# A change to a kernel

A Trainium2 kernel in raw Bass. Each change is traced through the code before it is run; then its result is given, and at the end why.

## The inputs

From the reference program:

~~~python
kernel_name = 'mk_conv_attn_hybrid_d2_conv_nchw128_c48a10'
~~~

The reference program's inputs, by name, type and shape:

~~~text
x: float32 [4, 128, 64, 64]
L0_conv_norm_w: float32 [128]
L0_conv_norm_b: float32 [128]
L0_conv_Wq: float32 [128, 128]
L0_conv_bq: float32 [128]
L0_conv_Wk: float32 [128, 128]
L0_conv_bk: float32 [128]
L0_conv_Wv: float32 [128, 128]
L0_conv_bv: float32 [128]
L0_conv_Wo: float32 [128, 128]
L0_conv_bo: float32 [128]
L1_attn_W_kv: float32 [2048, 128]
L1_attn_q_proj: float32 [8, 128]
L1_ffn_router_w: float32 [128, 8]
L1_ffn_router_b: float32 [8]
L1_ffn_expert_w: float32 [8, 128, 128]
L1_ffn_expert_b: float32 [8, 128]
~~~

## The kernel

This version passes the check below. Parts that the changes do not touch are left out, as marked.

~~~python
from contextlib import ExitStack
import concourse.bass as bass
from concourse import mybir
F32 = mybir.dt.float32
F32R = mybir.dt.float32r
ALU = mybir.AluOpType
ACT = mybir.ActivationFunctionType
AX = mybir.AxisListType
ds = bass.ds
C = 128
BANK = 512
QB = 256
QT = QB // C
GROUPS = 32
EPS = 1e-5
def softmax_attention(nc, x, norm_w, norm_b, Wq, bq, Wk, bk, Wv, bv, Wo, bo, t_dram):
    B, _, H, W = x.shape
    N = H * W
    NB = N // QB
    KT = N // C
# ... lines 21 to 24 left out
    XW = N // XCH
# ... lines 26 to 30 left out
    RING = 4
    x_v = x.rearrange("b c h w -> b c (h w)")
    with ExitStack() as ctx:
        def sb(name, shape, dt=F32):
            return ctx.enter_context(nc.sbuf_tensor(name, shape, dt))
        def sem(name):
            return ctx.enter_context(nc.semaphore(name))
# ... lines 38 to 46 left out
        ident, gavg = sb("ident", [C, C]), sb("gavg", [C, C])
# ... lines 48 to 64 left out
        pt_ps = ctx.enter_context(nc.psum_tensor("pt_ps", [C, RING, 2, QB], F32))
        om_ps = ctx.enter_context(nc.psum_tensor("om_ps", [C, 2, BANK], F32))
        w_in, x_in, t_out = sem("w_in"), sem("x_in"), sem("t_out")
        const_a, const_b = sem("const_a"), sem("const_b")
        wt_pe, wt_cp, wp_pe, wp_cp = sem("wt_pe"), sem("wt_cp"), sem("wp_pe"), sem("wp_cp")
        bn_done, gn_step, gn_tmp = sem("bn_done"), sem("gn_step"), sem("gn_tmp")
        gn_pe, gn_ln, gn_rs = sem("gn_pe"), sem("gn_ln"), sem("gn_rs")
        h_done = sem("h_done")
        kp_pe, k_h, k_l = sem("kp_pe"), sem("k_h"), sem("k_l")
        vp_pe, v_h, v_l = sem("vp_pe"), sem("v_h"), sem("v_l")
        q_pe, q_h, q_l = sem("q_pe"), sem("q_h"), sem("q_l")
        sc_pe, sc_cp, mx_done = sem("sc_pe"), sem("sc_cp"), sem("mx_done")
        exp_done = sem("exp_done")
        tr_pe, p_hi, p_lo, pv_pe = sem("tr_pe"), sem("p_hi"), sem("p_lo"), sem("pv_pe")
        den_done, inv_done, rb_pe, rb_cp = sem("den_done"), sem("inv_done"), sem("rb_pe"), sem("rb_cp")
        on_done, t_done = sem("on_done"), sem("t_done")
# ... lines 81 to 125 left out
        def _(pool):
            nc.gpsimd.memset(ident[:], 0.0).then_inc(const_a, 1)
            nc.gpsimd.memset(gavg[:], float(GROUPS) / C).then_inc(const_a, 1)
            nc.gpsimd.memset(epsc[:], EPS).then_inc(const_b, 1)
            pool.wait_ge(const_a, 2)
            nc.gpsimd.affine_select(out=ident[:], in_=ident[:], compare_op=ALU.not_equal, fill=1.0, base=0,
                                    pattern=[[-1, C]], channel_multiplier=1).then_inc(const_b, 1)
            per = C // GROUPS
            gv = gavg[:].rearrange("p (g c) -> p g c", c=per)
            nc.gpsimd.affine_select(out=gv, in_=gv, compare_op=ALU.is_ge, fill=0.0, base=0,
                                    pattern=[[-per, GROUPS], [0, per]], channel_multiplier=1).then_inc(const_a, 1)
            pool.wait_ge(const_a, 3)
            nc.gpsimd.affine_select(out=gv, in_=gv, compare_op=ALU.is_ge, fill=0.0, base=per - 1,
                                    pattern=[[per, GROUPS], [0, per]], channel_multiplier=-1).then_inc(const_b, 1)
        @block.tensor
        def _(pe):
# ... lines 142 to 154 left out
            def project_v(b, g):
# ... lines 156 to 158 left out
                for i in range(4):
                    kt = g * 4 + i
                    mm = pe.matmul(dst[:, i * C:(i + 1) * C], hn[:, kt * C:(kt + 1) * C], wvo[:],
                                   start=True, stop=True)
                mm.then_inc(vp_pe, 1)
# ... lines 164 to 174 left out
            def turn(n, par, s, first):
# ... lines 176 to 179 left out
                for k in range(2):
                    for qt in range(QT):
                        kt = 2 * s + k
                        mm = pe.transpose(pt_ps[:, s % RING, k, qt * C:(qt + 1) * C],
                                          s_sb[:, par, qt, kt * C:(kt + 1) * C], ident[:])
                mm.then_inc(tr_pe, 1)
            def weigh(n, par, s, at):
# ... lines 187 to 192 left out
                for k in range(2):
# ... lines 194 to 196 left out
                    mm = pe.matmul(o, v_hi[:, kt, :], pt_lo[:, s % RING, k, :], start=False, stop=(kt == KT - 1))
                mm.then_inc(pv_pe, 1)
            def spread_sums(n, p):
                pe.wait_ge(inv_done, n + 1)
                for qt in range(QT):
                    mm = pe.matmul(om_ps[:, 1 - p, qt * C:(qt + 1) * C],
                                   rinv[:, p, qt:qt + 1].to_broadcast([C, C]), ident[:], start=True, stop=True)
                mm.then_inc(rb_pe, 1)
            def prepare():
                pe.wait_ge(w_in, 160)
                pe.wait_ge(const_b, 3)
                pe.transpose(om_ps[:, 0, 0:C], wv[:], ident[:]).then_inc(wt_pe, 1)
# ... lines 209 to 227 left out
            def blk(b, n, at, p, nxt=None, pair=None):
# ... lines 229 to 233 left out
                for s in range(STEPS):
# ... lines 235 to 256 left out
                    if s == (RB_LAST if last else RB_AT):
# ... lines 258 to 261 left out
                        elif nxt is not None:
# ... lines 263 to 269 left out
        def _(act):
# ... lines 271 to 277 left out
            def exps(n, par, qt, c):
                if c == 0:
                    act.wait_ge(mx_done, n * QT + (qt + 1))
                sl = s_sb[:, par, qt, c * XW:(c + 1) * XW]
                nc.scalar.activation(sl, sl, ACT.Exp, bias=nmax[:, par, qt:qt + 1],
                                     accum_out=rsum[:, par, qt, c:c + 1]).then_inc(exp_done, 1)
            def group_scale(b):
# ... lines 285 to 287 left out
                nc.scalar.activation(gst[:, 5:6], gst[:, 4:5], ACT.Exp, scale=-0.5).then_inc(gn_rs, 1)
            def normalise(b, c):
# ... lines 290 to 292 left out
                nc.scalar.activation(hn[:, c * NW:(c + 1) * NW], xs, ACT.Identity, bias=gb[:],
                                     scale=ga[:]).then_inc(h_done, 1)
# ... lines 295 to 319 left out
            def blk(b, n, at, p, nxt=None, pair=None):
                first, last = is_at(at, 0), is_at(at, NB - 1)
                ends = is_at(at, NB - 2, NB - 1)
                for s in range(STEPS):
# ... lines 324 to 331 left out
                    if nxt is not None and is_at(at, NB - 2):
# ... lines 333 to 336 left out
                    if nxt is not None and last:
# ... lines 338 to 352 left out
        def _(dve):
            def split_q(n, par, bank):
                dve.wait_ge(q_h, n + 1)
                nc.vector.scalar_tensor_tensor(out=q_lo[:, par, :], in0=om_ps[:, bank, 0:QB], scalar=bqc,
                                               in1=q_hi[:, par, :].bitcast(F32), op0=ALU.add,
                                               op1=ALU.subtract).then_inc(q_l, 1)
            def split_k(b, g):
                dve.wait_ge(k_h, b * KCH + (g + 1))
                sl = slice(g * BANK, (g + 1) * BANK)
                nc.vector.scalar_tensor_tensor(out=k_lo[:, sl], in0=s_ps[:, g % 2, :], scalar=bkc,
                                               in1=k_hi[:, sl].bitcast(F32), op0=ALU.add,
                                               op1=ALU.subtract).then_inc(k_l, 1)
            def score_copy(n, par, c):
                qt, kc = divmod(c, KCH)
                dve.wait_ge(sc_pe, n * CH + (c + 1))
                nc.vector.tensor_scalar(s_sb[:, par, qt, kc * BANK:(kc + 1) * BANK], s_ps[:, c % 2, :],
                                        SCALE, None, ALU.mult, ALU.max,
                                        accum_out=mx[:, par, qt, kc:kc + 1]).then_inc(sc_cp, 1)
                if kc == KCH - 1:
                    dve.wait_ge(sc_cp, n * CH + (c + 1))
                    nc.vector.tensor_reduce(nmax[:, par, qt:qt + 1], mx[:, par, qt, :], AX.X, ALU.max,
                                            negate=True).then_inc(mx_done, 1)
            def finish(n, at, par, bpar):
                dve.wait_ge(pv_pe, n * STEPS + STEPS)
                dve.wait_ge(rb_cp, n + 1)
                nc.vector.tensor_tensor(on[:], om_ps[:, par, 0:QB], rb_sb[:], ALU.mult).then_inc(on_done, 1)
                dve.wait_ge(on_done, n + 1)
                xs = xb[:, ds(bpar, 1), ds(at * QB, QB)].rearrange("c o n -> c (o n)")
                nc.vector.scalar_tensor_tensor(out=xs, in0=on[:], scalar=bvo[:], in1=xs, op0=ALU.add,
                                               op1=ALU.add).then_inc(t_done, 1)
# ... lines 383 to 387 left out
            def channel_moments(b):
# ... lines 389 to 392 left out
                nc.vector.tensor_tensor(gtmp[:], mom[:, 0:1], mom[:, 0:1], ALU.mult).then_inc(bn_done, 1)
                dve.wait_ge(bn_done, b * BN + (KCH + 2))
                nc.vector.tensor_tensor(mom[:, 1:2], mom[:, 1:2], gtmp[:], ALU.add).then_inc(gn_step, 1)
            def group_variance(b, bank):
# ... lines 397 to 399 left out
                nc.vector.scalar_tensor_tensor(out=gst[:, 2:3], in0=gst[:, 0:1], scalar=gst[:, 0:1],
                                               in1=gst[:, 1:2], op0=ALU.mult, op1=ALU.subtract).then_inc(gn_tmp, 1)
                dve.wait_ge(gn_tmp, b * 2 + 1)
                nc.vector.tensor_scalar(gst[:, 3:4], gst[:, 2:3], -1.0, 0.0, ALU.mult, ALU.max).then_inc(gn_step, 1)
            def scale_shift(b):
                dve.wait_ge(gn_rs, b + 1)
                nc.vector.tensor_tensor(ga[:], gst[:, 5:6], gnw, ALU.mult).then_inc(gn_tmp, 1)
                dve.wait_ge(gn_tmp, b * 2 + 2)
                nc.vector.tensor_tensor(gtmp[:], gst[:, 0:1], ga[:], ALU.mult).then_inc(bn_done, 1)
                dve.wait_ge(bn_done, b * BN + BN)
                nc.vector.tensor_tensor(gb[:], gnb, gtmp[:], ALU.subtract).then_inc(gn_step, 1)
            def prepare():
# ... lines 412 to 417 left out
                nc.vector.tensor_tensor(bvo[:], om_ps[:, 0, C:C + 1], boc, ALU.add).then_inc(wp_cp, 1)
# ... lines 419 to 425 left out
            def lead(b):
                for c in range(CH):
                    score_copy(b * NB, 0, c)
                    if c % 2:
                        g = c // 2
                        dve.wait_ge(v_h, b * VG + (g + 1))
                        dst = slice(g * 4, g * 4 + 4)
                        nc.vector.tensor_tensor(v_lo[:, dst, :].rearrange("p a c -> p (a c)"),
                                                pt_ps[:, g % RING, :, :].rearrange("p k q -> p (k q)"),
                                                v_hi[:, dst, :].rearrange("p a c -> p (a c)").bitcast(F32),
                                                ALU.subtract).then_inc(v_l, 1)
            def blk(b, n, at, p, nxt=None, pair=None):
# ... lines 438 to 442 left out
                for s in range(STEPS):
                    if pair is not None and p == 0 and s == 1 or nxt is not None and is_at(at, NB - 2) and s == 0:
# ... lines 445 to 448 left out
                    nc.vector.tensor_tensor(pt_lo[:, s % RING, :, :], pt_ps[:, s % RING, :, :],
                                            pt_hi[:, s % RING, :, :].bitcast(F32), ALU.subtract).then_inc(p_lo, 1)
                    if s == LAG + 1 and not first:
                        finish(n - 1, at - 1, 1 - p, b % 2)
                    if pair is not None and p == 0 and s == 1:
                        moments(b + 1, pair - 1)
                    if nxt is not None and is_at(at, NB - 2):
# ... lines 456 to 463 left out
                    if nxt is not None and last:
# ... lines 465 to 472 left out
                    if s == 9:
                        dve.wait_ge(exp_done, n * 2 * XCH + 2 * XCH)
                        nc.vector.tensor_reduce(rden[:, p, :], rsum[:, p, :, :], AX.X, ALU.add).then_inc(den_done, 1)
# ... lines 476 to 480 left out
def scan_attention_and_experts(nc, t_dram, W_kv, q_proj, router_w, router_b, expert_w, expert_b, out):
    B, _, H, W = out.shape
    N = H * W
    HEADS = q_proj.shape[0]
    E = router_w.shape[1]
    TOK = BANK
    SUPERS = N // TOK
    NBLK = B * SUPERS
    TT = TOK // C
    QUAD = 32
    GRP = TT * B
    V_LAG, F_LAG = 5, 11
    STEPS = NBLK + F_LAG
# ... lines 494 to 500 stand in the diff
    rs_d = nc.dram_tensor("norm_rows", (SUPERS, B, TOK), F32, kind="Internal").ap()
    with ExitStack() as ctx:
        def sb(name, shape, dt=F32):
            return ctx.enter_context(nc.sbuf_tensor(name, shape, dt))
        def psum(name, shape):
            return ctx.enter_context(nc.psum_tensor(name, shape, F32))
        def sem(name):
            return ctx.enter_context(nc.semaphore(name))
# ... lines 509 to 525 stand in the diff
        tp = sb("tp", [C, NP, TOK])
        tv = sb("tv", [C, NV, TOK])
        rb = sb("rb", [C, 2, TOK])
        xf = sb("xf", [C, TOK])
        xh, xl = sb("xh", [C, NX, TOK], F32R), sb("xl", [C, NX, TOK], F32R)
        sq = sb("sq", [C, B, TOK])
        sk = sb("sk", [C, HEADS, TOK])
        bq = sb("bq", [C, 3, HALF, TOK])
        ay = sb("ay", [C, HEADS, TOK])
        acc = sb("acc", [C, 2, TOK])
        carry = sb("carry", [C, B, HEADS])
        xg = sb("xg", [C, 3, TOK])
# ... lines 538 to 550 stand in the diff
        ewf = bq[:, 1, 0:2, :].rearrange("p h n -> p (h n)")
        v_ps = psum("v_ps", [C, 2, BANK])
        k_ps = psum("k_ps", [C, BANK])
        row_ps = psum("row_ps", [C, BANK])
        g_ps = psum("g_ps", [C, 2, BANK])
        mo_ps = psum("mo_ps", [C, BANK])
        st_ps = psum("st_ps", [C, BANK])
        tp_in = [sem(f"tp_in{i}") for i in range(NP)]
        tv_in = [sem(f"tv_in{i}") for i in range(NV)]
        t_out = [sem(f"t_out{i}") for i in range(NV)]
        b_in = [sem(f"b_in{i}") for i in range(3)]
        rb_in = [sem(f"rb_in{i}") for i in range(2)]
        wkv_in, ew_in, w_in, rows_out, rs_out = (sem(n) for n in ("wkv_in", "ew_in", "w_in", "rows_out", "rs_out"))
        cst0, cst1, cst2, cst3 = (sem(n) for n in ("cst0", "cst1", "cst2", "cst3"))
        wc_dve, wt_pe, wt_hi, wt_lo = (sem(n) for n in ("wc_dve", "wt_pe", "wt_hi", "wt_lo"))
        ec_pe, ec_act = sem("ec_pe"), sem("ec_act")
        sqa_act, mean_pe, m2_act, sqmean_pe, diff_dve, var_dve, ln_act, rs_act = (
            sem(n) for n in ("sqa_act", "mean_pe", "m2_act", "sqmean_pe", "diff_dve", "var_dve", "ln_act", "rs_act"))
        xf_pool, xh_act, xl_pool = sem("xf_pool"), sem("xh_act"), sem("xl_pool")
        k_pe, k_act, s_pe = sem("k_pe"), sem("k_act"), sem("s_pe")
        m_dve, d_dve, e_act, u_dve, ri_dve, b_dve = (
            sem(n) for n in ("m_dve", "d_dve", "e_act", "u_dve", "ri_dve", "b_dve"))
# ... lines 573 to 580 stand in the diff
        def after(eng, s, count):
            if count > 0:
                eng.wait_ge(s, count)
        def place(i):
            s, b = divmod(i, B)
# ... lines 586 to 591 stand in the diff
            return j // B + 1 if j % B == r and j // B + 1 < SUPERS else None
        def norm2_at(j, r):
            s = (j - (9 if r == 1 else 10)) // B
            return s if j % B == r and 0 <= s < SUPERS else None
        @block.sync
        def _(sp):
            def load_p(i):
                s, b, cols = place(i)
                after(sp, xf_pool, i - NP + 1)
# ... lines 601 to 610 left out
            def norm_rows(s):
                sp.wait_ge(rs_act, s + 1)
                for b in range(B):
                    sp.dma_start(rs_d[s, b:b + 1, :], rs_r[QUAD * b:QUAD * b + 1, :]).then_inc(rs_out, 16)
            def norm_spread(i):
                s, b, cols = place(i)
                sp.wait_ge(rs_out, 16 * B * (s + 1))
                after(sp, xf_pool, i - 1)
                sp.dma_start(rb[:, i % 2, :], rs_d[s, b:b + 1, :].to_broadcast([C, TOK])).then_inc(rb_in[i % 2], 16)
            def weight_rows(s):
                sp.wait_ge(b_dve, s + 1)
                for g in range(4):
                    sp.dma_start(rows_d[s, :, g, :], b_r[QUAD * g:QUAD * g + 2 * B, :]).then_inc(rows_out, 16)
            def weight_spread(i, j):
# ... lines 625 to 634 left out
                sp.dma_start(bq[:, q % 3, :, :].rearrange("p g n -> p (g n)"),
                             src.to_broadcast([C, HALF * TOK])).then_inc(b_in[q % 3], 16)
            for i in range(B):
                load_p(i)
            sp.dma_start(wkv, W_kv.rearrange("(h d two) c -> d h two c", h=HEADS, two=2)).then_inc(wkv_in, 16)
# ... lines 640 to 642 left out
            sp.dma_start(rbias[:], router_b.rearrange("(o e) -> o e", o=1).to_broadcast([C, E])).then_inc(w_in, 16)
            sp.wait_ge(cst0, 1)
            for r in range(8):
                sp.dma_start(ebf[16 * r + E:16 * r + 2 * E, :], expert_b).then_inc(w_in, 16)
# ... lines 647 to 651 left out
            for j in range(STEPS + 1):
                k, v, f = j, j - V_LAG, j - F_LAG
# ... lines 654 to 665 left out
                if rows_at(j) is not None:
# ... lines 667 to 671 left out
            for r in range(NV):
                sp.wait_ge(t_out[r], 16 * len(range(r, NBLK, NV)))
        @block.gpsimd
        def _(pool):
            nc.gpsimd.memset(ebf[:], 0.0).then_inc(cst0, 1)
# ... lines 677 to 693 stand in the diff
                after(pool, xh_act, i)
                after(pool, xl_pool, i)
                nc.gpsimd.tensor_tensor(xf[:], tp[:, i % NP, :], rb[:, i % 2, :], ALU.mult).then_inc(xf_pool, 1)
            def low(i):
                pool.wait_ge(xh_act, i + 1)
                nc.gpsimd.tensor_tensor(xl[:, i % NX, :], xf[:], xh[:, i % NX, :].bitcast(F32),
                                        ALU.subtract).then_inc(xl_pool, 1)
            def add_head(v, h):
                pool.wait_ge(y_dve, v * HEADS + h + 1)
# ... lines 703 to 705 left out
                if h == 1:
                    after(pool, t2_dve, v - 1)
                else:
                    pool.wait_ge(y_pool, v * YP + h - 1 + (1 if h > 4 else 0))
                nc.gpsimd.tensor_tensor(a, ay[:, 0, :] if h == 1 else a, ay[:, h, :], ALU.add).then_inc(y_pool, 1)
                if h == HALF - 1 or h == HEADS - 1:
                    s, b, cols = place(v)
                    lo = h - (HALF - 1)
                    nc.gpsimd.tensor_copy(carry[:, b, lo:h + 1],
                                          ay[:, lo:h + 1, TOK - 1:TOK].rearrange("p h o -> p (h o)")).then_inc(y_pool, 1)
            scaled(0)
            low(0)
            for j in range(STEPS):
                k, v = j, j - V_LAG
                for h in range(HEADS):
# ... lines 721 to 727 left out
        def _(pe):
            def mean(s):
                for b in range(B):
                    i = s * B + b
                    pe.wait_ge(tp_in[i % NP], 16 * (i // NP + 1))
                    mm = pe.matmul(st_ps[QUAD * b:QUAD * (b + 1), :], mc[:], tp[:, i % NP, :], start=True, stop=True)
                mm.then_inc(mean_pe, 1)
            def square_mean(s):
                pe.wait_ge(m2_act, s + 1)
                pe.wait_ge(sqa_act, B * (s + 1))
                for b in range(B):
                    mm = pe.matmul(st_ps[QUAD * b:QUAD * (b + 1), :], mc[:], sq[:, b, :], start=True, stop=True)
                mm.then_inc(sqmean_pe, 1)
            def logits(s):
                pe.wait_ge(sqb_act, B * (s + 1))
                pe.wait_ge(t2_dve, B * (s + 1))
                after(pe, var_dve, min(s + 4, SUPERS))
                for b in range(B):
                    pe.matmul(st_ps[QUAD * b:QUAD * (b + 1), :], rwz[:], tv[:, (s * B + b) % NV, :], start=True, stop=False)
                for b in range(B):
                    mm = pe.matmul(st_ps[QUAD * b:QUAD * (b + 1), :], ez[:], sq[:, b, :], start=False, stop=True)
                mm.then_inc(lg_pe, 1)
            def turn_logits(s):
                pe.wait_ge(lg_act, s + 1)
                for c in range(TT):
                    mm = pe.transpose(st_ps[:, c * C:(c + 1) * C], l_sb[:, c * C:(c + 1) * C], ident[:])
                mm.then_inc(lt_pe, 1)
            def turn_gates(s):
                pe.wait_ge(gate, GATE * s + GATE)
                for c in range(TT):
                    mm = pe.transpose(st_ps[:, c * C:(c + 1) * C],
                                      g32[:, c * B:(c + 1) * B, :].rearrange("p b r -> p (b r)"), ident[:])
                mm.then_inc(gt_pe, 1)
            def project(dst, h, two, i):
                pe.matmul(dst, w_hi[:, h, two, :], xh[:, i % NX, :], start=True, stop=False)
                pe.matmul(dst, w_hi[:, h, two, :], xl[:, i % NX, :], start=False, stop=False)
                return pe.matmul(dst, w_lo[:, h, two, :], xh[:, i % NX, :], start=False, stop=True)
# ... lines 765 to 773 stand in the diff
                s, b, cols = place(k)
                pe.wait_ge(k_act, k * HEADS + HALF * (half + 1))
                if b == 0 and half == 0:
                    after(pe, d_dve, s)
                for g in range(4):
                    h = HALF * half + g
                    r = half + 2 * b
                    mm = pe.matmul(row_ps[QUAD * g:QUAD * (g + 1), :], qz[:, h, 7 - r:7 - r + QUAD], sk[:, h, :],
                                   start=(b == 0 and half == 0), stop=(b == B - 1 and half == 1))
                if b == B - 1 and half == 1:
                    mm.then_inc(s_pe, 1)
            def spread(f, e):
                s, b, cols = place(f)
# ... lines 787 to 807 stand in the diff
                for i in range(TT):
                    mm = pe.transpose(dst[:, g % 2, i * C:(i + 1) * C], wkv[:, g * TT + i, :], ident[:])
                mm.then_inc(wt_pe, 1)
            pe.wait_ge(ew_in, 16)
            pe.wait_ge(w_in, 16 * 11)
            pe.wait_ge(cst3, 1)
            pe.matmul(k_ps[:], center[:], ewf[:, 0:BANK], start=True, stop=True).then_inc(ec_pe, 1)
            pe.matmul(mo_ps[:], center[:], ewf[:, BANK:2 * BANK], start=True, stop=True).then_inc(ec_pe, 1)
            pe.wait_ge(var_dve, 1)
            pe.matmul(st_ps[:, 0:E], center[:], rw[:], start=True, stop=True).then_inc(ec_pe, 1)
            pe.wait_ge(wt_lo, HALF)
            pe.wait_ge(ec_act, 3)
            pe.wait_ge(cst3, 6)
            for j in range(STEPS):
                k, v, f = j, j - V_LAG, j - F_LAG
                for h in range(HEADS):
# ... lines 824 to 827 left out
                    if stage(f) and h + 1 < E:
# ... lines 829 to 831 left out
                    if norm1_at(j, 1) is not None and h == 0:
# ... lines 833 to 837 left out
                    if norm1_at(j, 0) is not None and h == 6:
                        mean(norm1_at(j, 0))
                    if norm2_at(j, 1) is not None and h == 3:
                        logits(norm2_at(j, 1))
                    if norm2_at(j, 1) is not None and h == 5:
                        turn_logits(norm2_at(j, 1))
# ... lines 844 to 847 left out
                    if norm2_at(j, 2) is not None and h == 7:
                        turn_gates(norm2_at(j, 2))
        @block.scalar
        def _(act):
            def square_in(s, b):
                i = s * B + b
                act.wait_ge(tp_in[i % NP], 16 * (i // NP + 1))
                after(act, lg_pe, min(s - 3, SUPERS))
                nc.scalar.activation(sq[:, b, :], tp[:, i % NP, :], ACT.Square).then_inc(sqa_act, 1)
            def square_of_mean(s):
                act.wait_ge(mean_pe, s + 1)
                after(act, var_dve, s)
                nc.scalar.activation(v_r[:], st_ps[:], ACT.Square).then_inc(m2_act, 1)
            def norm_scale(s):
                act.wait_ge(var_dve, s + 1)
                after(act, rs_out, 16 * B * s)
                nc.scalar.activation(rs_r[:], v_r[:], ACT.Ln, bias=epsc[:]).then_inc(ln_act, 1)
                act.wait_ge(ln_act, s + 1)
                nc.scalar.activation(rs_r[:], rs_r[:], ACT.Exp, scale=-0.5).then_inc(rs_act, 1)
            def high(i):
                act.wait_ge(xf_pool, i + 1)
                after(act, v_pe, (i - NX + 1) * HEADS)
# ... lines 870 to 878 stand in the diff
            def old_weight(v, h):
                q = 2 * v + h // HALF
                act.wait_ge(b_in[q % 3], 16 * (q // 3 + 1))
                after(act, y_pool, (v - 1) * YP + (HALF if h < HALF else YP))
                nc.scalar.activation(ay[:, h, :], bq[:, q % 3, h % HALF, :], ACT.Identity, bias=ones[:],
                                     scale=-1.0).then_inc(a_act, 1)
            def square_out(s, b):
                act.wait_ge(t2_dve, s * B + b + 1)
                act.wait_ge(sqmean_pe, min(s + 4, SUPERS))
                nc.scalar.activation(sq[:, b, :], tv[:, (s * B + b) % NV, :], ACT.Square).then_inc(sqb_act, 1)
# ... lines 889 to 894 stand in the diff
                nc.scalar.activation(rst2[:], var2[:], ACT.Ln, bias=epsc[:]).then_inc(ln2_act, 1)
                act.wait_ge(ln2_act, s + 1)
                nc.scalar.activation(rst2[:], rst2[:], ACT.Exp, scale=-0.5).then_inc(rst2_act, 1)
            def hold_gates(s):
                act.wait_ge(gt_pe, s + 1)
                nc.scalar.copy(gt[:, s % 2, :], st_ps[:]).then_inc(gt_act, 1)
            nc.scalar.preload_act_table_set("natural_log_exp_and_others")
            act.wait_ge(cst1, 5)
# ... lines 903 to 907 left out
            for g in range(HALF):
                act.wait_ge(wt_pe, g + 1)
                src = v_ps if g < 2 else g_ps
                nc.scalar.copy(w_hi[:].rearrange("p h w c -> p (h w c)")[:, g * BANK:(g + 1) * BANK],
                               src[:, g % 2, :]).then_inc(wt_hi, 1)
                if g == 1:
                    high(0)
            ewv = ew[:].rearrange("p e c -> p (e c)")
            act.wait_ge(ec_pe, 1)
            nc.scalar.copy(ewv[:, 0:BANK], k_ps[:]).then_inc(ec_act, 1)
# ... lines 918 to 924 stand in the diff
                for h in range(HEADS):
                    if stage(v):
                        silu_value(v, h)
                        old_weight(v, h)
                    if stage(k):
                        silu_key(k, h)
                    if rows_at(j) is not None and h == 2:
# ... lines 932 to 936 left out
                    if norm1_at(j, 0) is not None and h in (4, 5):
                        for b in (2 * h - 8, 2 * h - 7):
                            square_in(norm1_at(j, 0), b)
                    if norm1_at(j, 0) is not None and h == 7:
                        square_of_mean(norm1_at(j, 0))
                    if norm2_at(j, 1) is not None and h in (1, 2):
                        for b in (2 * h - 2, 2 * h - 1):
# ... lines 944 to 949 stand in the diff
                            norm_scale(norm1_at(j, 1))
                        if norm2_at(j, 1) is not None:
                            gate_scale(norm2_at(j, 1))
# ... lines 953 to 962 stand in the diff
        def _(dve):
            def variance(s):
                dve.wait_ge(sqmean_pe, s + 1)
                dve.wait_ge(m2_act, s + 1)
                nc.vector.tensor_tensor(v_r[:], st_ps[:], v_r[:], ALU.subtract).then_inc(diff_dve, 1)
                dve.wait_ge(diff_dve, s + 1)
                nc.vector.tensor_scalar(v_r[:], v_r[:], 0.0, None, ALU.max).then_inc(var_dve, 1)
            def maxima(s):
                dve.wait_ge(s_pe, s + 1)
                after(dve, d_dve, s)
                nc.vector.tensor_tensor_scan(m_r[:], row_ps[:], zeros[:], LOWEST if s == 0 else m_r[:, TOK - 1:TOK],
                                             ALU.max, ALU.add).then_inc(m_dve, 1)
            def shifted(s):
                dve.wait_ge(m_dve, s + 1)
                after(dve, b_dve, s)
                nc.vector.tensor_tensor(e_r[:], row_ps[:], m_r[:], ALU.subtract).then_inc(d_dve, 1)
            def sums(s):
                dve.wait_ge(e_act, s + 1)
                after(dve, ri_dve, s)
                nc.vector.tensor_tensor_scan(u_r[:], e_r[:], zeros[:], 0.0 if s == 0 else u_r[:, TOK - 1:TOK],
                                             ALU.add, ALU.add).then_inc(u_dve, 1)
            def inverse(s):
                dve.wait_ge(u_dve, s + 1)
                after(dve, rows_out, 64 * s)
                nc.vector.reciprocal(b_r[:], u_r[:]).then_inc(ri_dve, 1)
            def new_weights(s):
                dve.wait_ge(ri_dve, s + 1)
                nc.vector.tensor_tensor(b_r[:], b_r[:], e_r[:], ALU.mult).then_inc(b_dve, 1)
            def weigh(v, h):
                q = 2 * v + h // HALF
                dve.wait_ge(b_in[q % 3], 16 * (q // 3 + 1))
                dve.wait_ge(v_act, v * HEADS + h + 1)
                zv = v_ps[:, h % 2, :]
                nc.vector.tensor_tensor(zv, bq[:, q % 3, h % HALF, :], zv, ALU.mult).then_inc(z_dve, 1)
            def scan(v, h):
                s, b, cols = place(v)
                dve.wait_ge(z_dve, v * HEADS + h + 1)
                dve.wait_ge(a_act, v * HEADS + h + 1)
                if s:
                    dve.wait_ge(y_pool, (v - B) * YP + (HALF if h < HALF else YP))
                nc.vector.tensor_tensor_scan(ay[:, h, :], ay[:, h, :], v_ps[:, h % 2, :],
                                             0.0 if s == 0 else carry[:, b, h:h + 1], ALU.mult, ALU.add).then_inc(y_dve, 1)
            def residual(v):
# ... lines 1006 to 1008 left out
                nc.vector.scalar_tensor_tensor(out=tt, in0=acc[:, v % 2, :], scalar=1.0 / HEADS, in1=tt, op0=ALU.mult,
                                               op1=ALU.add).then_inc(t2_dve, 1)
            def gated(f, e):
                dve.wait_ge(g_pe, f * E + e + 1)
                after(dve, x_pe, f * E + e - 2)
                nc.vector.tensor_tensor(xg[:, e % 3, :], g_ps[:, e % 2, :], tv[:, f % NV, :], ALU.mult).then_inc(xg_dve, 1)
            def output(f):
                dve.wait_ge(x_pe, f * E + E)
# ... lines 1017 to 1080 stand in the diff
            nc.vector.tensor_scalar(wsum[:], wsum[:], -1.0 / C, None, ALU.mult).then_inc(wc_dve, 1)
# ... lines 1082 to 1088 stand in the diff
                dve.wait_ge(wt_hi, g + 1)
                cols = slice(g * BANK, (g + 1) * BANK)
                src = v_ps if g < 2 else g_ps
                nc.vector.tensor_tensor(w_lo[:].rearrange("p h w c -> p (h w c)")[:, cols], src[:, g % 2, :],
                                        w_hi[:].rearrange("p h w c -> p (h w c)")[:, cols].bitcast(F32),
# ... lines 1094 to 1110 stand in the diff
                    output(f - 1)
                for h in range(HEADS):
                    if stage(v):
                        weigh(v, h)
                    if stage(f):
                        if h == 0:
                            gated(f, 0)
                        if h + 1 < E:
# ... lines 1119 to 1121 left out
                    if rows_at(j) is not None:
# ... lines 1123 to 1133 left out
                    if norm1_at(j, 1) is not None and h == 1:
# ... lines 1135 to 1137 left out
                    if norm2_at(j, 1) is not None and h == 6:
                        token_variance(norm2_at(j, 1))
                    if norm2_at(j, 2) is not None:
                        gates(norm2_at(j, 2), h)
def hybrid_layers(nc, x, norm_w, norm_b, Wq, bq, Wk, bk, Wv, bv, Wo, bo, W_kv, q_proj, router_w, router_b,
                  expert_w, expert_b, out):
    B, _, H, W = x.shape
# ... lines 1145 to 1169 left out
~~~

## The check

Each version is built for the chip and then run in the instruction-level simulator with its race detector on. The run must end, and the outputs must be finite and agree with the reference within bounds. A version can fail by a data race, a semaphore race, a deadlock, NaN or inf, wrong values, a read of memory that it has not written, or a refusal by the build. The simulator fills memory that was never written with NaN and refuses most reads of bytes that still belong to an earlier tile.

## Change 1, to the kernel above

~~~diff
--- before.py
+++ after.py
@@ -494,7 +494,8 @@
     NP, NV, NX = 8, 9, 7
     HALF = HEADS // 2
     YP = HEADS + 1
-    GATE = 18
+    GATE = 22
+    FAR = 1.0e30
     LOWEST = -3.0e38
     out_v = out.rearrange("b c h w -> b c (h w)")
     rows_d = nc.dram_tensor("weight_rows", (SUPERS, B * 2, HALF, TOK), F32, kind="Internal").ap()
@@ -509,17 +510,15 @@
         w_hi, w_lo = sb("w_hi", [C, HEADS, 2, C], F32R), sb("w_lo", [C, HEADS, 2, C], F32R)
         ew = sb("ew", [C, E, C])
         ebf = sb("ebf", [C, C])
-        eb_hi, eb_lo = sb("eb_hi", [C, C], F32R), sb("eb_lo", [C, C], F32R)
+        eb_hi, eb_lo = sb("eb_hi", [C, B, C], F32R), sb("eb_lo", [C, B, C], F32R)
         qcol = sb("qcol", [C, HEADS])
         qz = sb("qz", [C, HEADS, QUAD + 7])
         rw = sb("rw", [C, E])
         rwz, ez, mc = sb("rwz", [C, QUAD]), sb("ez", [C, QUAD]), sb("mc", [C, QUAD])
         rbias = sb("rbias", [C, E])
         ident, center = sb("ident1", [C, C]), sb("center", [C, C])
-        sel16 = sb("sel16", [C, 16])
-        sel_e = sb("sel_e", [C, E, C], F32R)
-        before = sb("before", [C, E, E])
-        place_i = sb("place_i", [C, E])
+        sel = sb("sel", [C, B, E], F32R)
+        late = sb("late", [C, E])
         zeros = sb("zeros", [C, TOK])
         epsc, ones = sb("epsc1", [C, 1]), sb("ones", [C, 1])
         wsum = sb("wsum", [C, 2 * HEADS])
@@ -538,13 +537,10 @@
         m_r, e_r, u_r, b_r = (sb(n, [C, TOK]) for n in ("m_r", "e_r", "u_r", "b_r"))
         v_r, rs_r = sb("v_r", [C, TOK]), sb("rs_r", [C, TOK])
         l_sb = sb("l_sb", [C, TOK])
-        lraw = sb("lraw", [C, GRP, E + 2])
         var2, rst2 = sb("var2", [C, GRP]), sb("rst2", [C, GRP])
-        lg = sb("lg", [C, GRP, E])
-        ge = sb("ge", [C, GRP, E, E])
-        r1, r2, pick, sl, dl, th = (sb(n, [C, GRP, E]) for n in ("r1", "r2", "pick", "sl", "dl", "th"))
-        ssum = sb("ssum", [C, GRP])
-        gg = sb("gg", [C, GRP, 2, E])
+        msq2 = sb("msq2", [C, GRP])
+        top1, top2, place1, place2, share, gap = (sb(n, [C, GRP]) for n in ("top1", "top2", "place1", "place2", "share", "gap"))
+        pick1, pick2 = sb("pick1", [C, GRP, E]), sb("pick2", [C, GRP, E])
         g32 = sb("g32", [C, GRP, QUAD])
         gt = sb("gt", [C, 2, TOK], F32R)
         wkv = bq[:, 0, :, :].rearrange("p h n -> p (h n)").rearrange("p (x c) -> p x c", c=C)
@@ -573,8 +569,8 @@
         v_pe, v_act, a_act, z_dve, y_dve, y_pool, t2_dve = (
             sem(n) for n in ("v_pe", "v_act", "a_act", "z_dve", "y_dve", "y_pool", "t2_dve"))
         sqb_act, lg_pe, lg_act, lt_pe = sem("sqb_act"), sem("lg_pe"), sem("lg_act"), sem("lt_pe")
-        var2_dve, ln2_act, rst2_act, gate, th_act = (
-            sem(n) for n in ("var2_dve", "ln2_act", "rst2_act", "gate", "th_act"))
+        var2_dve, msq2_act, ln2_act, rst2_act, gate, th_act = (
+            sem(n) for n in ("var2_dve", "msq2_act", "ln2_act", "rst2_act", "gate", "th_act"))
         gt_pe, gt_act, g_pe, xg_dve, x_pe, out_dve = (
             sem(n) for n in ("gt_pe", "gt_act", "g_pe", "xg_dve", "x_pe", "out_dve"))
         block = ctx.enter_context(nc.Block())
@@ -586,6 +582,12 @@
             return s, b, slice(s * TOK, (s + 1) * TOK)
         def stage(i):
             return 0 <= i < NBLK
+        def two_banks(k):
+            return k < V_LAG
+        def key_bank(k, h):
+            return v_ps[:, 1, :] if two_banks(k) and h % 2 else k_ps[:]
+        def turned():
+            return st_ps[:].rearrange("p (g r) -> p g r", r=QUAD)
         def rows_at(j):
             return j // B - 1 if j % B == 0 and 0 <= j // B - 1 < SUPERS else None
         def norm1_at(j, r):
@@ -677,17 +679,19 @@
             nc.gpsimd.memset(mc[:], 1.0 / C).then_inc(cst1, 1)
             nc.gpsimd.memset(epsc[:], EPS).then_inc(cst1, 1)
             nc.gpsimd.memset(ident[:], 0.0).then_inc(cst1, 1)
-            nc.gpsimd.memset(before[:], 1.0).then_inc(cst1, 1)
+            nc.gpsimd.memset(late[:], 1.0).then_inc(cst1, 1)
             nc.gpsimd.memset(ones[:], 1.0).then_inc(cst1, 1)
             pool.wait_ge(cst1, 5)
             nc.gpsimd.affine_select(out=ident[:], in_=ident[:], compare_op=ALU.not_equal, fill=1.0, base=0,
                                     pattern=[[-1, C]], channel_multiplier=1).then_inc(cst2, 1)
-            nc.gpsimd.affine_select(out=before[:], in_=before[:], compare_op=ALU.is_gt, fill=0.0, base=0,
-                                    pattern=[[1, E], [-1, E]], channel_multiplier=0).then_inc(cst2, 1)
+            for e in range(E):
+                nc.gpsimd.memset(late[:, e:e + 1], float(E - e))
             nc.gpsimd.memset(zeros[:], 0.0).then_inc(cst2, 1)
             nc.gpsimd.memset(qz[:], 0.0).then_inc(cst2, 1)
             nc.gpsimd.memset(rwz[:], 0.0).then_inc(cst2, 1)
             nc.gpsimd.memset(ez[:], 0.0).then_inc(cst2, 1)
+            nc.gpsimd.memset(eb_hi[:].bitcast(F32), 0.0).then_inc(cst2, 1)
+            nc.gpsimd.memset(eb_lo[:].bitcast(F32), 0.0).then_inc(cst2, 1)
             def scaled(i):
                 pool.wait_ge(tp_in[i % NP], 16 * (i // NP + 1))
                 pool.wait_ge(rb_in[i % 2], 16 * (i // 2 + 1))
@@ -765,9 +769,11 @@
             def key(k, h):
                 if h == 0:
                     pe.wait_ge(xl_pool, k + 1)
-                after(pe, k_act, k * HEADS + h)
-                project(k_ps[:], h, 0, k).then_inc(k_pe, 1)
+                after(pe, k_act, k * HEADS + h - (1 if two_banks(k) else 0))
+                project(key_bank(k, h), h, 0, k).then_inc(k_pe, 1)
             def value(v, h):
+                if v == 0 and h == 0:
+                    pe.wait_ge(k_act, V_LAG * HEADS)
                 after(pe, y_dve, v * HEADS + h - 1)
                 project(v_ps[:, h % 2, :], h, 1, v).then_inc(v_pe, 1)
             def row_sums(k, half):
@@ -787,21 +793,20 @@
                 if e == 0:
                     pe.wait_ge(gt_act, s + 1)
                 after(pe, xg_dve, f * E + e - 1)
-                rows = slice(QUAD * b, QUAD * (b + 1))
-                pe.matmul(g_ps[:, e % 2, :], sel_e[rows, e, :], gt[rows, s % 2, :], start=True, stop=True).then_inc(g_pe, 1)
+                pe.matmul(g_ps[:, e % 2, :], sel[:, b, e:e + 1].to_broadcast([C, C]), gt[:, s % 2, :],
+                          start=True, stop=True).then_inc(g_pe, 1)
             def expert_bias(f):
                 s, b, cols = place(f)
                 after(pe, out_dve, f)
-                rows = slice(QUAD * b, QUAD * (b + 1))
-                pe.matmul(mo_ps[:], eb_hi[rows, :], gt[rows, s % 2, :], start=True, stop=False)
-                pe.matmul(mo_ps[:], eb_lo[rows, :], gt[rows, s % 2, :], start=False, stop=False)
+                pe.matmul(mo_ps[:], eb_hi[:, b, :], gt[:, s % 2, :], start=True, stop=False)
+                pe.matmul(mo_ps[:], eb_lo[:, b, :], gt[:, s % 2, :], start=False, stop=False)
             def expert(f, e):
                 pe.wait_ge(xg_dve, f * E + e + 1)
                 pe.matmul(mo_ps[:], ew[:, e, :], xg[:, e % 3, :], start=False, stop=(e == E - 1)).then_inc(x_pe, 1)
             pe.wait_ge(cst1, 5)
             mean(0)
             square_mean(0)
-            pe.wait_ge(cst2, 6)
+            pe.wait_ge(cst2, 7)
             pe.wait_ge(wc_dve, 3)
             for g in range(HALF):
                 dst = v_ps if g < 2 else g_ps
@@ -870,9 +875,7 @@
                 nc.scalar.copy(xh[:, i % NX, :], xf[:]).then_inc(xh_act, 1)
             def silu_key(k, h):
                 act.wait_ge(k_pe, k * HEADS + h + 1)
-                if h == 0:
-                    after(act, k_pe, k * HEADS + 1)
-                nc.scalar.activation(sk[:, h, :], k_ps[:], ACT.Silu).then_inc(k_act, 1)
+                nc.scalar.activation(sk[:, h, :], key_bank(k, h), ACT.Silu).then_inc(k_act, 1)
             def silu_value(v, h):
                 act.wait_ge(v_pe, v * HEADS + h + 1)
                 nc.scalar.activation(v_ps[:, h % 2, :], v_ps[:, h % 2, :], ACT.Silu).then_inc(v_act, 1)
@@ -889,6 +892,9 @@
             def hold_logits(s):
                 act.wait_ge(lg_pe, s + 1)
                 nc.scalar.copy(l_sb[:], st_ps[:]).then_inc(lg_act, 1)
+            def token_mean_square(s):
+                act.wait_ge(lt_pe, s + 1)
+                nc.scalar.activation(msq2[:].unsqueeze(2), turned()[:, :, E:E + 1], ACT.Square).then_inc(msq2_act, 1)
             def gate_scale(s):
                 act.wait_ge(var2_dve, s + 1)
                 after(act, gate, GATE * s)
@@ -918,7 +924,7 @@
             act.wait_ge(ec_pe, 2)
             nc.scalar.copy(ewv[:, BANK:2 * BANK], mo_ps[:]).then_inc(ec_act, 1)
             act.wait_ge(ec_pe, 3)
-            act.wait_ge(cst2, 6)
+            act.wait_ge(cst2, 7)
             nc.scalar.copy(rwz[:, 0:E], st_ps[:, 0:E]).then_inc(ec_act, 1)
             for j in range(STEPS):
                 k, v, f = j, j - V_LAG, j - F_LAG
@@ -944,6 +950,8 @@
                             square_out(norm2_at(j, 1), b)
                     if norm2_at(j, 1) is not None and h == 4:
                         hold_logits(norm2_at(j, 1))
+                    if norm2_at(j, 1) is not None and h == 6:
+                        token_mean_square(norm2_at(j, 1))
                     if h == 7 and (norm1_at(j, 1) is not None or norm2_at(j, 1) is not None):
                         nc.scalar.preload_act_table_set("natural_log_exp_and_others")
                         if norm1_at(j, 1) is not None:
@@ -953,10 +961,10 @@
                         nc.scalar.preload_act_table_set("silu_and_others")
                     if stage(k + 1) and h == 4:
                         high(k + 1)
-                    if norm2_at(j, 2) is not None and h == 5:
+                    if norm2_at(j, 2) is not None and h == 4:
                         s = norm2_at(j, 2)
-                        act.wait_ge(gate, GATE * s + 13)
-                        nc.scalar.activation(th[:], dl[:], ACT.Tanh).then_inc(th_act, 1)
+                        act.wait_ge(gate, GATE * s + 15)
+                        nc.scalar.activation(share[:], gap[:], ACT.Tanh, scale=0.5).then_inc(th_act, 1)
                     if norm2_at(j, 2) is not None and h == 7:
                         hold_gates(norm2_at(j, 2))
         @block.vector
@@ -1017,64 +1025,64 @@
                 tt = tv[:, f % NV, :]
                 nc.vector.tensor_tensor(tt, mo_ps[:], tt, ALU.add).then_inc(out_dve, 1)
             def token_variance(s):
-                dve.wait_ge(lt_pe, s + 1)
-                nc.vector.tensor_copy(lraw[:], st_ps[:].rearrange("p (g r) -> p g r", r=QUAD)[:, :, 0:E + 2]).then_inc(gate, 1)
+                x = turned()
+                dve.wait_ge(msq2_act, s + 1)
+                nc.vector.tensor_tensor(var2[:].unsqueeze(2), x[:, :, E + 1:E + 2], msq2[:].unsqueeze(2),
+                                        ALU.subtract).then_inc(gate, 1)
                 dve.wait_ge(gate, GATE * s + 1)
-                mm = lraw[:, :, E:E + 1].rearrange("p g o -> p (g o)")
-                qq = lraw[:, :, E + 1:E + 2].rearrange("p g o -> p (g o)")
-                nc.vector.tensor_tensor(var2[:], mm, mm, ALU.mult).then_inc(gate, 1)
-                dve.wait_ge(gate, GATE * s + 2)
-                nc.vector.tensor_tensor(var2[:], qq, var2[:], ALU.subtract).then_inc(gate, 1)
-                dve.wait_ge(gate, GATE * s + 3)
                 nc.vector.tensor_scalar(var2[:], var2[:], 0.0, None, ALU.max).then_inc(var2_dve, 1)
             def gates(s, slot):
                 def ready(k):
                     dve.wait_ge(gate, GATE * s + k)
-                scale = rst2[:].unsqueeze(2).to_broadcast([C, GRP, E])
+                def wide(a):
+                    return a[:].unsqueeze(2).to_broadcast([C, GRP, E])
+                x = turned()
+                lg, work = x[:, :, 0:E], x[:, :, 2 * E:3 * E]
+                lates = late[:].unsqueeze(1).to_broadcast([C, GRP, E])
+                def first_of(source, top, where, pick, k):
+                    nc.vector.tensor_reduce(top[:], source, AX.X, ALU.max).then_inc(gate, 1)
+                    ready(k + 1)
+                    nc.vector.tensor_tensor(work, source, wide(top), ALU.is_equal).then_inc(gate, 1)
+                    ready(k + 2)
+                    nc.vector.tensor_tensor(work, work, lates, ALU.mult).then_inc(gate, 1)
+                    ready(k + 3)
+                    nc.vector.tensor_reduce(where[:], work, AX.X, ALU.max).then_inc(gate, 1)
+                    ready(k + 4)
+                    nc.vector.tensor_tensor(pick[:], work, wide(where), ALU.is_equal).then_inc(gate, 1)
                 if slot == 0:
                     dve.wait_ge(rst2_act, s + 1)
-                    nc.vector.tensor_tensor(lg[:], lraw[:, :, 0:E], scale, ALU.mult).then_inc(gate, 1)
-                    ready(4)
-                    nc.vector.tensor_tensor(lg[:], lg[:], rbias[:].unsqueeze(1).to_broadcast([C, GRP, E]),
+                    nc.vector.tensor_tensor(lg, lg, wide(rst2), ALU.mult).then_inc(gate, 1)
+                    ready(2)
+                    nc.vector.tensor_tensor(lg, lg, rbias[:].unsqueeze(1).to_broadcast([C, GRP, E]),
                                             ALU.add).then_inc(gate, 1)
                 if slot == 1:
-                    ready(5)
-                    nc.vector.tensor_tensor(ge[:], lg[:].unsqueeze(2).to_broadcast([C, GRP, E, E]),
-                                            lg[:].unsqueeze(3).to_broadcast([C, GRP, E, E]), ALU.is_ge).then_inc(gate, 1)
+                    ready(3)
+                    first_of(lg, top1, place1, pick1, 3)
                 if slot == 2:
-                    ready(6)
-                    nc.vector.tensor_tensor(ge[:], ge[:], before[:].unsqueeze(1).to_broadcast([C, GRP, E, E]),
-                                            ALU.mult).then_inc(gate, 1)
+                    ready(8)
+                    nc.vector.scalar_tensor_tensor(out=lg, in0=pick1[:], scalar=-FAR, in1=lg, op0=ALU.mult,
+                                                   op1=ALU.add).then_inc(gate, 1)
+                    ready(9)
+                    first_of(lg, top2, place2, pick2, 9)
                 if slot == 3:
-                    ready(7)
-                    nc.vector.tensor_reduce(r1[:], ge[:], AX.X, ALU.add)
-                    nc.vector.tensor_reduce(r2[:], ge[:].rearrange("p t i j -> p t j i"), AX.X, ALU.add).then_inc(gate, 1)
-                if slot == 4:
-                    ready(8)
-                    nc.vector.tensor_tensor(pick[:], r1[:], r2[:], ALU.subtract).then_inc(gate, 1)
-                    ready(9)
-                    nc.vector.tensor_tensor(pick[:], pick[:], place_i[:].unsqueeze(1).to_broadcast([C, GRP, E]),
-                                            ALU.is_lt).then_inc(gate, 1)
-                    ready(10)
-                    nc.vector.tensor_tensor(sl[:], pick[:], lg[:], ALU.mult).then_inc(gate, 1)
-                    ready(11)
-                    nc.vector.tensor_reduce(ssum[:], sl[:], AX.X, ALU.add).then_inc(gate, 1)
-                    ready(12)
-                    nc.vector.scalar_tensor_tensor(out=dl[:], in0=ssum[:].unsqueeze(2).to_broadcast([C, GRP, E]),
-                                                   scalar=-0.5, in1=lg[:], op0=ALU.mult, op1=ALU.add).then_inc(gate, 1)
+                    nc.vector.tensor_tensor(gap[:], top1[:], top2[:], ALU.subtract).then_inc(gate, 1)
+                    ready(14)
+                    nc.vector.tensor_tensor(work, pick1[:], pick2[:], ALU.subtract).then_inc(gate, 1)
+                if slot == 5:
+                    dve.wait_ge(th_act, s + 1)
+                    nc.vector.tensor_scalar(share[:], share[:], 0.5, 0.5, ALU.mult, ALU.add).then_inc(gate, 1)
+                    ready(17)
+                    nc.vector.tensor_tensor(work, work, wide(share), ALU.mult).then_inc(gate, 1)
+                    ready(18)
+                    nc.vector.tensor_tensor(x[:, :, E:2 * E], work, pick2[:], ALU.add).then_inc(gate, 1)
+                    ready(19)
+                    nc.vector.tensor_tensor(x[:, :, 0:E], x[:, :, E:2 * E], wide(rst2), ALU.mult).then_inc(gate, 1)
                 if slot == 6:
-                    dve.wait_ge(th_act, s + 1)
-                    nc.vector.tensor_scalar(th[:], th[:], 0.5, 0.5, ALU.mult, ALU.add).then_inc(gate, 1)
-                    ready(14)
-                    nc.vector.tensor_tensor(gg[:, :, 1, :], th[:], pick[:], ALU.mult).then_inc(gate, 1)
-                    ready(15)
-                    nc.vector.tensor_tensor(gg[:, :, 0, :], gg[:, :, 1, :], scale, ALU.mult).then_inc(gate, 1)
-                    ready(16)
-                    ggv = gg[:].rearrange("p g two e -> p g (two e)")
+                    ready(20)
                     hi, lo = g32[:, :, 0:16], g32[:, :, 16:32]
-                    nc.vector.tensor_copy(hi.bitcast(F32R), ggv).then_inc(gate, 1)
-                    ready(17)
-                    nc.vector.tensor_tensor(lo, ggv, hi, ALU.subtract).then_inc(gate, 1)
+                    nc.vector.tensor_copy(hi.bitcast(F32R), x[:, :, 0:2 * E]).then_inc(gate, 1)
+                    ready(21)
+                    nc.vector.tensor_tensor(lo, x[:, :, 0:2 * E], hi, ALU.subtract).then_inc(gate, 1)
             dve.wait_ge(wkv_in, 16)
             nc.vector.tensor_reduce(wsum[:], wkv, AX.X, ALU.add).then_inc(wc_dve, 1)
             dve.wait_ge(wc_dve, 1)
@@ -1082,7 +1090,7 @@
             dve.wait_ge(wc_dve, 2)
             nc.vector.tensor_tensor(wkv, wkv, wsum[:].unsqueeze(2).to_broadcast([C, 2 * HEADS, C]),
                                     ALU.add).then_inc(wc_dve, 1)
-            dve.wait_ge(cst2, 6)
+            dve.wait_ge(cst2, 7)
             nc.vector.tensor_scalar(center[:], ident[:], -1.0 / C, None, ALU.add).then_inc(cst3, 1)
             variance(0)
             for g in range(HALF):
@@ -1094,17 +1102,19 @@
                                         ALU.subtract).then_inc(wt_lo, 1)
             dve.wait_ge(w_in, 16 * 11)
             nc.vector.tensor_copy(qz[:, :, 7:8].rearrange("p h o -> p (h o)"), qcol[:]).then_inc(cst3, 1)
-            nc.vector.tensor_reduce(sel16[:], ident[:].rearrange("p (q x) -> p x q", x=16), AX.X, ALU.add).then_inc(cst0, 1)
-            nc.vector.tensor_reduce(place_i[:], before[:], AX.X, ALU.add).then_inc(cst0, 1)
-            nc.vector.tensor_copy(eb_hi[:], ebf[:]).then_inc(cst0, 1)
-            dve.wait_ge(cst0, 4)
-            nc.vector.tensor_copy(sel_e[:], sel16[:, 0:E].unsqueeze(2).to_broadcast([C, E, C])).then_inc(cst3, 1)
-            nc.vector.tensor_scalar(place_i[:], place_i[:], -5.0, None, ALU.add).then_inc(cst0, 1)
-            nc.vector.tensor_tensor(eb_lo[:], ebf[:], eb_hi[:].bitcast(F32), ALU.subtract).then_inc(cst3, 1)
+            idv = ident[:].rearrange("p (b two x) -> p b two x", b=B, two=2)
+            nc.vector.tensor_tensor(sel[:], idv[:, :, 0, 0:E], idv[:, :, 1, 0:E], ALU.add).then_inc(cst3, 1)
+            for b in range(B):
+                rows = slice(QUAD * b, QUAD * (b + 1))
+                nc.vector.tensor_copy(eb_hi[rows, b, :], ebf[rows, :]).then_inc(cst0, 1)
+            dve.wait_ge(cst0, 1 + B)
+            for b in range(B):
+                rows = slice(QUAD * b, QUAD * (b + 1))
+                mm = nc.vector.tensor_tensor(eb_lo[rows, b, :], ebf[rows, :], eb_hi[rows, b, :].bitcast(F32), ALU.subtract)
+            mm.then_inc(cst3, 1)
             dve.wait_ge(ec_act, 3)
             nc.vector.tensor_copy(rwz[:, E:E + 1], mc[:, 0:1]).then_inc(cst3, 1)
             nc.vector.tensor_copy(ez[:, E + 1:E + 2], mc[:, 0:1]).then_inc(cst3, 1)
-            dve.wait_ge(cst0, 5)
             for j in range(STEPS + 1):
                 v, f = j - V_LAG, j - F_LAG
                 if stage(f - 1):
~~~

### Trace

1. The diff, in order.
- `GATE` goes from 18 to 22; `FAR` is new.
- `eb_hi`, `eb_lo` become `[C, B, C]`; `sel`, `late`, `msq2`, `top*`, `place*`, `share`, `gap`, `pick*` replace the old gate buffers.
- Semaphore `msq2_act` and helpers `two_banks`, `key_bank`, `turned` are new.
- Pool fills `late` and zeroes `eb_hi`, `eb_lo`; `cst2` waits become 7.
- `key` alternates `k_ps` and `v_ps[:, 1, :]` for k < 5; `value(0, 0)` gains a wait.
- `spread` and `expert_bias` contract over all 128 partitions.
- `silu_key` loses a wait; `token_mean_square` is added; Tanh moves to h = 4.
- `token_variance` reads `st_ps` directly, and `gates` works in place in it.
- The DVE prologue builds `sel` and per-batch `eb_hi`, `eb_lo`.

2. Sizes. `st_ps[QUAD * b:QUAD * (b + 1), :]` and `square_in` over b = 0..3 give B = 4, so GRP = 16. The loops give HEADS = E = 8. SBUF gains 3 KiB for `eb_*` and loses `sel_e` and `ge`, 4 KiB each, so space shrinks.

3. Constant counts. `cst2` is raised by `ident`, `zeros`, `qz`, `rwz`, `ez`, `eb_hi`, `eb_lo`, which is 7. `cst3` is raised by `center`, `qz`, `sel`, `eb_lo`, `rwz`, `ez`, which is 6, as `pe.wait_ge(cst3, 6)` needs. `cst0` is 1 from Pool plus 4 copies, matching `1 + B`. The dropped `cst0, 5` wait guarded `place_i`, which is gone.

4. Is `late` written before DVE reads it? The 1.0 fill is separated from the column fills by `pool.wait_ge(cst1, 5)`. The column memsets carry no increment and touch disjoint columns. The Trainium skill, "GPSIMD Engine Reference", says a core starts the next instruction once it finishes its share of the present one, and that completion needs all eight cores with writes landed. The six later memsets therefore complete after each core's `late` work, and `dve.wait_ge(cst2, 7)` precedes every read. The same wait puts the zeroing before `tensor_copy(eb_hi[rows, b, :], ...)`.

5. Key banks. `key(k, h)` waits for `k_act >= 8k + h - 1`, meaning the Silu of flat index 8k + h - 2 is done.
- (0,0) and (0,1) do not wait and write `k_ps` and `v_ps` bank 1. Both are free after `wt_lo >= HALF` and `ec_act >= 3`.
- (0,2) waits for 1, the reader of `k_ps`.
- (1,0) waits for 7, Silu (0,6), the last reader of `k_ps`.
- (4,7) waits for 38, Silu (4,5), the last reader of bank 1.
- (5,0) waits for 40 and returns to one bank.
`value(0, 0)` waits for `k_act >= 40`, so bank 1 is released before `value(0, 1)` writes it. The call sites in lines 824 to 831 are left out. The wait removed from `silu_key` was `k_pe >= 8k + 1`, identical to the one above it at h = 0.

6. Counting `gate` for s = 0. `token_variance` gives 1. Slot 0 gives 2 and 3. Slot 1 gives 4 to 8 behind `ready(3)` to `ready(7)`. Slot 2 gives 9, then 10 to 14. Slot 3 gives 15 (`gap`) and 16 (`work`). Slot 5 gives 17 to 20 and slot 6 gives 21 and 22. The total equals `GATE`, so `turn_gates` waits for 22, 44 and onward, all reachable.

7. Can a wait be met by the wrong increment? Three places lack a wait between neighbours: `ready(14)` follows the issue of `gap`, ACT waits for 15 while 16 is issued, and write 16 is covered only by `ready(17)`. All increments of `gate` come from DVE, attached to engine instructions. The Trainium skill, "PSUM — Partial Sum Buffer", calls the VectorE queue strict FIFO and says attached updates fire at completion; it does not state a completion order for VectorE in so many words. `gap` reads `top2`, written at 10 and covered by `ready(10)`. Write 16 overwrites `work` after `ready(14)`, its last reader. Instruction 17 sits behind the `th_act` round trip. No missing data wait shows here.

8. Who else touches the `st_ps` bank while DVE holds it? `turn_logits` writes it at r = 1, h = 5. ACT squares column E behind `lt_pe`, and DVE starts behind `msq2_act`. PE returns in `turn_gates` behind `gate >= 22(s+1)`, and ACT in `hold_gates` behind `gt_pe`. `mean` runs at r = 0 and `square_mean` precedes `logits`, both outside this window. The overwrite of columns E and E+1 at increment 19 comes after both readers. The next writes of `msq2` and `g32` follow `lt_pe`, which follows `turn_gates(s)` on PE, where matmuls finish in program order.

9. Operand legality on DVE. That same page allows one tensor input from PSUM per VectorE instruction. Each new instruction pairs one PSUM view (`lg`, `work`, `x[...]`) with an SBUF operand (`msq2`, `top`, `late`, `pick`, `rst2`, `share`, `hi`). All PSUM writes are fp32. The `eb_lo` subtraction has both inputs on the same `rows`, hence the same quadrant. `work`, columns 16 to 23 of each group, is written before it is read.

10. Deadlock? Tanh at ACT h = 4 waits for DVE slot 3, and DVE slot 5 waits for `th_act`. Slot 3 needs nothing from ACT h = 4 in the printed lines. `token_mean_square` at h = 6 needs PE h = 5. DVE at h = 6 issues `weigh`, `gated` and `scan` before `token_variance`, and what PE needs of DVE before `key(k, 6)` comes at the latest from `scan(v, 4)` and `gated(f, 5)`, so it is issued ahead of the new wait. No cycle forms.

11. Values. `late` is 8..1, so the maximum of `mask * late` marks the lowest tied index, giving one pick. Adding `-1e30` stays finite and removes it for the second search. `0.5 + 0.5 * tanh(0.5 * gap)` is sigmoid(top1 − top2), as the old `dl` form gave. `(pick1 - pick2) * share + pick2` yields share and 1 − share. Columns 0:8 hold gate × `rst2` and 8:16 the gate, the old `gg` layout. With x = 16, `sel[p, b, e]` is 1 at p = 32b + e and 32b + 16 + e, selecting the hi and lo rows. `eb_hi[:, b, :]` is nonzero only in quadrant b, at offsets 8:16 and 24:32, the unscaled gate rows. The zero rows multiply finite `gt` data.

12. Build. Two forms are new: a float32 memset through `.bitcast(F32)` into buffers that a float32r matmul reads, and a zero-step float32r stationary operand `sel[:, b, e:e + 1].to_broadcast([C, C])`. The Trainium skill does not say whether either is accepted, so this point stays open.

13. Weighing. Counts, orderings and arithmetic close on the printed lines, and no fault is certain. A refusal of either form in step 12 would come first and is the largest remaining risk. A report on the unsignalled `late` fills or on the waits of step 7 is a smaller one. The riskiest new access is DVE working in place in `st_ps`, closed by `dve.wait_ge(msq2_act, s + 1)` before it and `pe.wait_ge(gate, GATE * s + GATE)` after it. The forecast is a pass, with moderate confidence.

Verdict before the run: it passes the check (chance of passing: 54 in 100).

### Result

The version passed the check. It also gave the right result on a Trainium2 chip.

## Why change 1 passed

A near version failed with a data race:

~~~text
RaceCondition: Single-core race (core 0)
READ(gap) without proper synchronization with prior op WRITE(gap) which is DVE instruction #2780, but this READ is only synchronized with DVE instructions through #2777.
Prior Instruction I-15658 : DVE TensorTensor out=[dt.float32@gap_set:[[16, 128], [1, 16]]] in=[dt.float32@top1_set:[[16, 128], [1, 16]], dt.float32@top2_set:[[16, 128], [1, 16]]] op=AluOpType.subtract  update:S[gate]++1
Current Instruction I-13507 : ACT Activation wait:S[gate]>=14 out=[dt.float32@share_set:[[16, 128], [1, 16]]] in=[dt.float32@gap_set:[[16, 128], [1, 16]], 0, 0.5, 0] func=ActivationFunctionType.Tanh  update:S[th_act]++1
~~~

From that version to this one:

~~~diff
--- before.py
+++ after.py
@@ -964,5 +964,5 @@
                     if norm2_at(j, 2) is not None and h == 4:
                         s = norm2_at(j, 2)
-                        act.wait_ge(gate, GATE * s + 14)
+                        act.wait_ge(gate, GATE * s + 15)
                         nc.scalar.activation(share[:], gap[:], ACT.Tanh, scale=0.5).then_inc(th_act, 1)
                     if norm2_at(j, 2) is not None and h == 7:
~~~

The tightest place is the hand-over of `gap` from DVE to ACT through the renumbered `gate` count. The code gives, per s: `token_variance` 1, slot 0 2 and 3, slot 1 4 to 8, slot 2 9 to 14, slot 3 15 (`gap`) and 16 (`work`), slot 5 17 to 20, slot 6 21 and 22, which equals `GATE`. Only DVE raises `gate`.

The Tanh reads `gap`, so it needs increment 15, and `act.wait_ge(gate, GATE * s + 15)` waits for exactly that. The rule comes from the Trainium skill, "Trainium Architecture — The Big Picture": engines run independently and only a semaphore orders them.

The near version waited for `GATE * s + 14`, the count of the `pick2` write, one short. Its message names the pair: I-13507, the Tanh with `wait:S[gate]>=14` (so s = 0), reads `gap`, which I-15658 writes as `top1 - top2`. The read was ordered only through DVE #2777, likely the `pick2` write, while the `gap` write is #2780; the two between are likely h = 3 work that does not raise `gate`. On a chip that wait could let the Tanh read a stale `gap` (not run).

The old kernel's Tanh was protected the same way: `GATE * s + 13` matched the `dl` write.

The trace in hindsight. Step 6 decided it: its count puts `gap` at 15, matching the ACT wait examined in step 7.

Step 9 is false in "Each new instruction pairs one PSUM view": the `gap` subtraction has only SBUF operands, and `pick1 - pick2` has two SBUF inputs. The true fact is at most one PSUM input each.

Steps 5, 8 and 10 rested partly on left-out call sites.

The result settles step 12: both forms built and gave right values on the chip. The checker reported neither the unsignalled `late` fills nor the waits of step 7; VectorE completion order in general is not proved. Step 13 ranked `st_ps` riskiest, while the near version broke at `gap`.

To carry over. When a chain of DVE instructions that share one counting semaphore is rewritten, number every increment afresh and check that each wait on another engine that guards a read is at least the number of the instruction that writes the buffer it reads, and that the per-round constant equals the last number.
